# A change to a kernel

A Trainium2 kernel in raw Bass. Each change is traced through the code before it is run; then its result is given, and at the end why.

## The inputs

The reference program's inputs, by name, type and shape:

~~~text
L0_attn_x: float32 [1, 2048, 256]
L0_attn_w_qkv: float32 [768, 256]
L0_attn_w_out: float32 [256, 256]
L0_ffn_rg_w: float32 [16, 256]
L0_ffn_ru_w: float32 [16, 256]
L0_ffn_extra_scale: float32 [16]
L0_ffn_extra_bias: float32 [16]
L0_ffn_Wg: float32 [16, 176, 256]
L0_ffn_Wu: float32 [16, 176, 256]
L0_ffn_Wd: float32 [16, 256, 176]
L0_ffn_Sg: float32 [352, 256]
L0_ffn_Su: float32 [352, 256]
L0_ffn_Sd: float32 [256, 352]
L0_c: float32 [1, 256]
L0_wmod: float32 [256, 1536]
~~~

## The kernel

This version passes the check below. Parts that the changes do not touch are left out, as marked.

~~~python
from contextlib import ExitStack
import concourse.bass as bass
from concourse import mybir
P = 128
S_LEN, D = 2048, 256
HEADS, DH = 16, 16
CH = 64
KD = D // P
TILES = S_LEN // P
GROUPS = TILES // 2
NE, TOPK, FI = 16, 4, 176
FH = FI // 2
# ... lines 13 to 20 left out
WIN = 3 * CH
# ... lines 22 to 47 left out
    eng.nop(nofuse=True)
# ... lines 49 to 59 left out
        self.eng, self.sem, self.base, self.k = eng, sem, base, 0
# ... lines 61 to 64 left out
    def wait(self, is_plain=False):
# ... lines 66 to 78 left out
        ch.mark(eng.scalar_tensor_tensor(out=a, in0=y, scalar=-0.5, in1=y, op0=ALU.mult, op1=ALU.mult)).wait()
        ch.mark(eng.tensor_tensor(b, a, v, ALU.mult)).wait()
        to = rs[:, :] if i == 2 else y
        ch.mark(eng.scalar_tensor_tensor(out=to, in0=b, scalar=1.5, in1=y, op0=ALU.add, op1=ALU.mult)).wait()
    ch.mark(eng.scalar_tensor_tensor(out=nm[:, :], in0=mv[:, :, 0], scalar=-1.0, in1=rs[:, :], op0=ALU.mult, op1=ALU.mult))
# ... lines 84 to 87 left out
def load_keys(eng, T, g, par, m, loaded):
    hs = slice(m * HEADS // 2, (m + 1) * HEADS // 2)
# ... lines 90 to 92 left out
def load_keys_ahead(eng, T, m, loaded):
    hs = slice(m * HEADS // 2, (m + 1) * HEADS // 2)
# ... lines 95 to 101 left out
def store_rows(eng, T, g, u):
    eng.wait_ge(T["qk_lo"], 4 * g + 4)
    eng.dma_start(T["q_scr"][g].rearrange("l m c p x -> p (l m c) x"),
                  T["q_ev"][u].rearrange("p l m (c x) -> p (l m c) x", c=2).bitcast(F32)).then_inc(T["qk_st"][u], 16)
    eng.dma_start(T["k_scr"][g].rearrange("l m c p x -> p (l m c) x"),
                  T["k_ev"][u].rearrange("p l m (c x) -> p (l m c) x", c=2).bitcast(F32)).then_inc(T["qk_st"][u], 16)
def values(eng, T, bank, g, win, halves):
    u, hT, w_hl = g % 2, T["hT"], T["w_hl"]
    for c in halves:
        mm = three(eng, bank[0:win.stop - win.start, c * D:(c + 1) * D],
                   [(hT[:, u, k, 0, c, win], hT[:, u, k, 1, c, win], w_hl[:, k, 0, 2 * D:3 * D], w_hl[:, k, 1, 2 * D:3 * D])
                    for k in range(KD)])
    return mm
def keep_values(eng, T, bank, g):
    eng.wait_ge(T["v_mm"], g + 1)
    for n, rows in ((2 * g + 1, slice(0, P)), (2 * g, slice(CH, P))):
        eng.activation(T["VW"][rows, HEADS * n:HEADS * (n + 1), 0:2 * DH].rearrange("p h (w d) -> p w h d", w=2),
                       bank[rows, :].rearrange("p (w h d) -> p w h d", w=2, h=HEADS), ACT.Copy).then_inc(T["v_ev"], 1)
def split_hi(eng, T, e):
    eng.activation(T["gu_hi"][:, e, :], T["raw"][:, e, 0:W_GU], ACT.Copy).then_inc(T["w_hi2"], 1)
    eng.activation(T["dn_hi"][0:FH, e, :], T["raw"][0:FH, e, W_GU:W_EXP], ACT.Copy).then_inc(T["w_hi2"], 1)
def fill_up(nc, eng, A, T, low, high):
    for e in range(low, high):
        row = eng.value_load(T["pad_i"][0:1, e:e + 1])
        row = nc.s_assert_within(row, 0, NE * CAP, skip_runtime_bounds_check_because="a count of at most 2048 rows")
        eng.dma_start(T["xs_scr"][bass.ds(row, P), :], A["pads"][e * P:(e + 1) * P, :]).then_inc(T["pad_st"], 16)
def load_raw(eng, A, T, low, high, loaded):
    at = slice(low, high)
    eng.dma_start(T["raw"][:, at, 0:W_GU], A["egu"][:, at].rearrange("p e k x -> p e (k x)")).then_inc(loaded, 16)
    eng.dma_start(T["raw"][0:FH, at, W_GU:W_EXP], A["ed"][:, at].rearrange("p e k x -> p e (k x)")).then_inc(loaded, 16)
def project_qkv(nc, A, T, ctx, own):
    def sb(name, shape, dt=F32):
        return ctx.enter_context(nc.sbuf_tensor(name, shape, dt))
    def pb(name, shape):
        return ctx.enter_context(nc.psum_tensor(name, shape, F32))
    def sem(name):
        return own.enter_context(nc.semaphore(name))
    def sems(name, n):
        return [sem(f"{name}{i}") for i in range(n)]
    ident, iota_e, mod, VW, K2, MM = [T[x] for x in ("ident", "iota_e", "mod", "VW", "K2", "MM")]
    mask_key, mask_qry, tri, r_hl, esc, wo_hl = [T[x] for x in ("mask_key", "mask_qry", "tri", "r_hl", "esc", "wo_hl")]
    q_scr, k_scr = T["q_scr"], T["k_scr"]
    lent_used = [0]
    def lent(*shape):
        at, size = lent_used[0], shape[0] * shape[1] * (shape[2] if len(shape) > 2 else 1)
        lent_used[0] = at + size
        flat = T["lent"][:, at:at + size]
        return flat.rearrange("p (a b) -> p a b", a=shape[0]) if len(shape) == 2 else \
            flat.rearrange("p (a b c) -> p a b c", a=shape[0], b=shape[1])
    c_in = sb("c_in", [P, KD])
    c_tmp = sb("c_tmp", [P, 4, KD])
    c_col = sb("c_col", [P, KD, P])
    wmod = lent(KD, 6 * D)
    ones_f = sb("ones_f", [P, P])
    gate_a = sb("gate_a", [P, D])
    g_tmp = sb("g_tmp", [P, 3, D])
    w_raw = lent(KD, 3 * D)
    wo_raw = lent(KD, D)
    w_hl, hT = T["w_hl"], T["hT"]
    r_raw = sb("r_raw", [P, KD, 2 * NE])
    mk_raw = sb("mk_raw", [MASKS + 1, WIN + P])
    tri_raw = sb("tri_raw", [P, 2, P])
    x_low = lent(2, 2, D)
    x_high = T["x1"].rearrange("p (b j) d -> p b j d", b=2)
    x_in = [x_low[:, 0], x_low[:, 1], x_high[:, 0], x_high[:, 1]]
    ln_st = sb("ln_st", [P, 5, 6])
    ln_mv = sb("ln_mv", [P, 5, 4, 2])
    ln_nw = sb("ln_nw", [P, 4, 5])
    ln_rs = sb("ln_rs", [P, 3, 5])
    ln_nm = sb("ln_nm", [P, 3, 5])
    xn_f = sb("xn_f", [P, D])
    hT_f = sb("hT_f", [P, KD, WIN * 2])
    m_col = sb("m_col", [P, 2, KD])
    m_raw = T["m_raw"]
    xn = [lent(2, D), sb("xn_odd", [P, 2, D])]
    q_ev, k_ev = [], []
    for at in (FIRST * W_EXP - 4 * (4 * P + 2 * CH), 0, 16 * P):
        for ev, width in ((q_ev, 2 * P), (k_ev, 2 * P)):
            ev.append(T["lent"][:, at:at + 4 * width].bitcast(F32R).rearrange("p (l m x) -> p l m x", l=2, m=2))
            at += 4 * width
    kc_ev = T["lent"][:, FIRST * W_EXP - 8 * CH:FIRST * W_EXP].bitcast(F32R).rearrange("p (l m x) -> p l m x", l=2, m=2)
    TH = [pb(f"TH{i}", [P, 512]) for i in range(2)]
    QB = [pb(f"QB{i}", [P, 512]) for i in range(4)]
    VB = [pb(f"VB{i}", [P, 512]) for i in range(2)]
    c_ld, wm_ld, w_ld, k_ld, e_ld = sem("c_ld"), sems("wm_ld", 2), sem("w_ld"), sem("k_ld"), sem("e_ld")
    id_ld, wo_ld, vb_cp, r_hi, no_row = sem("id_ld"), sem("wo_ld"), sem("vb_cp"), sem("r_hi"), sem("no_row")
    c_exp, c_dve, c_col_done = sem("c_exp"), sem("c_dve"), sem("c_col_done")
    mod_mm, mod_cp, gate_pool = sem("mod_mm"), sem("mod_cp"), sem("gate_pool")
    w_hi, w_lo, wo_pool, wo_hi, wo_lo, cst = [sem(x) for x in ("w_hi", "w_lo", "wo_pool", "wo_hi", "wo_lo", "cst")]
    valid_set, z_st = sem("valid_set"), sem("z_st")
    xin_ld = sems("xin_ld", 4)
    ln1_dve, ln1_bn, ln1_pool, xn_ready = [sem(x) for x in ("ln1_dve", "ln1_bn", "ln1_pool", "xn_ready")]
    hT_mod = sem("hT_mod")
    th1_mm, hT_hi, hT_lo, mm_set = sem("th1_mm"), sem("hT_hi"), sem("hT_lo"), sem("mm_set")
    kc_st = sem("kc_st")
    qk_mm, qk_hi, qk_lo, qk_st = sem("qk_mm"), sem("qk_hi"), sem("qk_lo"), sems("qk_st", 3)
    q0_ld, k0_ld, k1_ld = sem("q0_ld"), sem("k0_ld"), sem("k1_ld")
    v_mm, v_ev, v0_mm, v0_ev, v_cp = sem("v_mm"), sem("v_ev"), sem("v0_mm"), sem("v0_ev"), sem("v_cp")
    T.update(valid_set=valid_set, k_ld=k_ld, e_ld=e_ld, z_st=z_st, cst=cst, mod_cp=mod_cp, wo_lo=wo_lo, qk_lo=qk_lo, qk_st=qk_st,
             q0_ld=q0_ld, k0_ld=k0_ld, k1_ld=k1_ld, v_mm=v_mm, v_ev=v_ev, v_cp=v_cp, mm_set=mm_set, q_ev=q_ev, k_ev=k_ev, th1_mm=th1_mm)
    block = T["block"]
    x_t = A["x"].rearrange("(c n q) d -> n c q d", c=2, n=TILES)
    def of_window(bank):
        return bank[:, 0:2 * WIN].rearrange("p (c x) -> p c x", c=2)
    def transposed(g, k):
        tiles = 3 if g == 0 else 2
        return TH[k][:, 0:tiles * P].rearrange("p (j c q) -> p c j q", j=tiles, c=2)
    def for_groups(eng, body):
        for g in range(GROUPS):
            body(g, g % 2, g // 2)
    @block.sync
    def _(eng):
        eng.dma_start(c_in[:, :], A["c"]).then_inc(c_ld, 16)
        def load_in(g):
            for c in range(2):
                first = c * (S_LEN // 2) + g * P
                eng.dma_start(x_in[g % 4][c * CH:(c + 1) * CH], A["x"][first:first + P, :].rearrange("(j q) d -> q j d", j=2)
                              ).then_inc(xin_ld[g % 4], 16)
        load_in(0)
        eng.dma_start(xn_f[CH:P, :], x_t[TILES - 1, 0]).then_inc(xin_ld[0], 16)
        eng.dma_start(ident[:, :], A["ident"]).then_inc(id_ld, 16)
        for g in range(1, 4):
            load_in(g)
        eng.wait_ge(xn_ready, 4)
        load_in(4)
        eng.wait_ge(xn_ready, 6)
        load_in(5)
        eng.dma_start(r_raw[:, :, 0:NE], A["rg"]).then_inc(e_ld, 16)
        eng.dma_start(r_raw[:, :, NE:2 * NE], A["ru"]).then_inc(e_ld, 16)
        eng.dma_start(esc[:, 0, :], A["escale"].partition_broadcast(P)).then_inc(e_ld, 16)
        eng.dma_start(esc[:, 1, :], A["ebias"].partition_broadcast(P)).then_inc(e_ld, 16)
        def group(g, u, i):
            if g < GROUPS - 1:
                store_rows(eng, T, g, g % 3)
            if g == 0:
                eng.wait_ge(qk_lo, 4)
                eng.dma_start(T["kc_scr"].rearrange("l m c p x -> p (l m c) x"),
                              kc_ev.rearrange("p l m (c x) -> p (l m c) x", c=2).bitcast(F32)).then_inc(kc_st, 16)
            if g < 2:
                eng.wait_ge(xn_ready, 2 * g + 8)
                load_in(g + 6)
            if g == GROUPS - 5:
                eng.wait_ge(qk_st[0], 32)
                load_queries(eng, T, 0, q0_ld)
            if g == GROUPS - 4:
                eng.wait_ge(kc_st, 16)
                for m in range(2):
                    load_keys(eng, T, 0, 0, m, k0_ld)
                    load_keys_ahead(eng, T, m, k0_ld)
            if g == GROUPS - 3:
                eng.wait_ge(qk_st[1], 32)
                for m in range(2):
                    load_keys(eng, T, 1, 1, m, k1_ld)
        for_groups(eng, group)
    @block.scalar
    def _(eng):
        eng.dma_start(wmod[:, :, 0:2 * D], A["wmod"][:, :, 0:2 * D]).then_inc(wm_ld[0], 16)
        eng.wait_ge(c_ld, 16)
        eng.activation(c_tmp[:, 0, :], c_in[:, :], ACT.Exp, scale=-1.0).then_inc(c_exp, 1)
        eng.wait_ge(xin_ld[0], 48)
        for j, w in enumerate(("wq", "wk", "wv")):
            eng.dma_start(w_raw[:, :, j * D:(j + 1) * D], A[w]).then_inc(w_ld, 16)
        eng.dma_start(wmod[:, :, 2 * D:6 * D], A["wmod"][:, :, 2 * D:6 * D]).then_inc(wm_ld[1], 16)
        def normalise_x(g):
            if g:
                eng.wait_ge(ln1_pool, INV_OPS)
            at, to = g, 1 - g
            for j in range(2):
                eng.activation(xn[g][:, j, :], x_in[g][:, j, :], ACT.Identity, bias=ln_nm[:, at, to + j:to + j + 1],
                               scale=ln_rs[:, at, to + j:to + j + 1]).then_inc(xn_ready, 1)
        def w_high(j):
            eng.wait_ge(w_ld, 48)
            eng.activation(w_hl[:, :, 0, j * D:(j + 1) * D], w_raw[:, :, j * D:(j + 1) * D], ACT.Copy).then_inc(w_hi, 1)
        def h_hi(g, par):
            eng.wait_ge(th1_mm, g + 1)
            if runs(g, 2):
                eng.wait_ge(v_mm, g - 1)
            for k in range(KD):
                if k:
                    eng.wait_ge(hT_mod, 2 * g + 1)
                eng.activation(hT[:, par, k, 0, :, 0 if g == 0 else CH:WIN].rearrange("p c (j q) -> p c j q", q=CH),
                               transposed(g, k), ACT.Identity, bias=m_col[:, 0, k:k + 1],
                               scale=m_col[:, 1, k:k + 1]).then_inc(hT_hi, 1)
# ... lines 285 to 288 left out
        eng.wait_ge(mod_cp, 2)
# ... lines 290 to 293 left out
        def group(g, u, i):
            b = g % 3
            for j, ev in enumerate((q_ev[b], q_ev[b], k_ev[b], k_ev[b])):
                if j == 2 and runs(g, 0, GROUPS - 2):
# ... lines 298 to 301 left out
                if g == 0 and j >= 2:
                    eng.activation(kc_ev[:, 0, j % 2, :].rearrange("p (c x) -> p c x", c=2), of_window(QB[j])[:, :, 0:CH],
                                   ACT.Copy)
                    eng.activation(ev[:, 0, j % 2, :].rearrange("p (c x) -> p c x", c=2), of_window(QB[j])[:, :, CH:WIN],
# ... lines 306 to 312 left out
            if g == GROUPS - 3:
                eng.wait_ge(k_ld, 64)
                eng.wait_ge(valid_set, 5)
                eng.wait_ge(q0_ld, LD)
            if GROUPS - 3 <= g < GROUPS - 1:
                c = g - (GROUPS - 3)
                eng.activation(T["Q2"][0][:, :, c, :], T["QC"][:, :, 1, :], ACT.Copy,
                               scale=T["half"][0:VALID + 1, c:c + 1]).then_inc(T["q_spread"], 1)
            if g == GROUPS - 2:
                eng.wait_ge(k0_ld, 4 * LD)
                eng.activation(K2[2][0:VALID, :, CH:P], K2[0][0:VALID, :, CH:P], ACT.Copy).then_inc(cst, 1)
            if g < GROUPS - 1:
                keep_values(eng, T, VB[u][:, :], g)
# ... lines 326 to 331 left out
            for x in {1: (0, 1), 2: (2, 3), 3: (4,), 4: (5, 6), 5: (7,)}.get(g, ()):
                eng.activation(MM[x // 4][0:MASKS, 4 * P * (x % 4):4 * P * (x % 4 + 1)].rearrange("p (h x) -> p h x", h=4),
                               mk_raw[0:MASKS, WIN:].unsqueeze(1).broadcast_to([MASKS, 4, P]), ACT.Copy).then_inc(mm_set, 1)
            if g == 3:
                eng.activation(mask_key[:, :], mk_raw[:, 0:WIN], ACT.Copy).then_inc(cst, 1)
                eng.activation(mask_qry[:, :], mk_raw[0:MASKS, WIN:], ACT.Copy).then_inc(cst, 1)
# ... lines 338 to 341 left out
            if isinstance(g, int) and g == GROUPS - 3:
# ... lines 343 to 346 left out
    def _(eng):
# ... lines 348 to 381 left out
        def gate(i):
            raw = m_raw[:, 3 * i, :]
            ch = Chain(eng, gate_pool, 5 * i)
# ... lines 385 to 392 left out
            eng.tensor_tensor((gate_a[:, :], T["gb"][:, :])[i], sign, size, ALU.mult).then_inc(gate_pool, 1)
        def values_on(g):
            eng.wait_ge(v_ev, 2 * g + 1)
            if g == GROUPS - 2:
                eng.wait_ge(gate_pool, 10)
                eng.wait_ge(mod_cp, 4)
            at = HEADS * (2 * g + 1)
            eng.tensor_scalar(VW[0:CH, at + HEADS:at + 2 * HEADS, 0:2 * DH], VW[0:CH, at:at + HEADS, 0:2 * DH], 1.0, None,
                              ALU.mult).then_inc(v_cp, 1)
# ... lines 402 to 408 left out
        def group(g, u, i):
# ... lines 410 to 413 left out
            if g == 3:
                eng.wait_ge(wo_ld, 16)
                eng.wait_ge(gate_pool, 5)
                for k in range(KD):
                    eng.tensor_tensor(wo_raw[:, k, :], wo_raw[:, k, :], gate_a[:, :], ALU.mult).then_inc(wo_pool, 1)
            if runs(g, 0, GROUPS - 2):
# ... lines 420 to 422 left out
    def _(eng):
# ... lines 424 to 446 left out
        def normalise_x(g):
# ... lines 448 to 450 left out
            eng.wait_ge(th1_mm, g - 1)
# ... lines 452 to 458 left out
        def h_lo(g, par):
            eng.wait_ge(th1_mm, g + 1)
# ... lines 461 to 469 left out
            for k in range(KD):
                dst = slice(0 if g == 0 else CH, WIN)
# ... lines 472 to 483 left out
        eng.tensor_scalar(m_col[:, 1, :], QB[0][:, KD:2 * KD], 1.0, None, ALU.add).then_inc(mod_cp, 1)
        eng.tensor_scalar(m_col[:, 0, :], QB[0][:, 0:KD], 1.0, None, ALU.mult).then_inc(mod_cp, 1)
# ... lines 486 to 488 left out
        eng.wait_ge(mod_cp, 2)
# ... lines 490 to 492 left out
        def constants(g):
            if g == 4:
                eng.tensor_scalar(mod[:, 0, :], m_raw[:, 1, :], 1.0, None, ALU.mult).then_inc(mod_cp, 1)
                eng.tensor_scalar(mod[:, 1, :], m_raw[:, 2, :], 1.0, None, ALU.add).then_inc(mod_cp, 1)
            elif g == 6:
                eng.wait_ge(gate_pool, 10)
                eng.wait_ge(mod_cp, 4)
# ... lines 500 to 503 left out
        def group(g, u, i):
            b = g % 3
            for j, ev in enumerate((q_ev[b], q_ev[b], k_ev[b], k_ev[b])):
                if j == 2 and g == 0:
                    moments_of_two(2)
                if j == 2 and runs(g, 0, GROUPS - 2):
                    h_lo(g + 1, 1 - u)
                eng.wait_ge(qk_hi, 4 * g + j + 1)
                if g == 0 and j >= 2:
# ... lines 513 to 515 left out
                    eng.tensor_tensor(lo.rearrange("p (c x) -> p c x", c=2), of_window(QB[j])[:, :, CH:WIN],
# ... lines 517 to 521 left out
            if runs(g, 0, GROUPS - 3):
# ... lines 523 to 526 left out
            if isinstance(g, int) and g == GROUPS - 2:
# ... lines 528 to 531 left out
    def _(eng):
# ... lines 533 to 543 left out
        def transpose_h(g, par):
# ... lines 545 to 551 left out
            mm.then_inc(th1_mm, 1)
# ... lines 553 to 560 left out
        eng.wait_ge(mod_cp, 2)
        def group(g, u, i):
            eng.wait_ge(hT_lo, 2 * g + 2)
            for j in range(4):
                if j == 2 and runs(g, 0, GROUPS - 2):
# ... lines 566 to 570 left out
                cols = slice((j // 2) * D + (j % 2) * P, (j // 2) * D + (j % 2) * P + P)
                if j < 2 or g:
                    dst = QB[j][:, 0:2 * P].rearrange("p (c x) -> p c x", c=2)
                    src = [[hT[:, u, k, hl, :, CH:WIN] for hl in range(2)] for k in range(KD)]
# ... lines 575 to 588 left out
            elif g < GROUPS - 1:
                eng.wait_ge(v_ev, 2 * g - 2)
            if g < GROUPS - 1:
                values(eng, T, VB[u], g, slice(CH, WIN), (0, 1)).then_inc(v_mm, 1)
            if g == 0:
                values(eng, T, VB[1], g, slice(0, CH), (0, 1)).then_inc(v0_mm, 1)
        for_groups(eng, group)
def attention_and_routing(nc, A, T, ctx, own):
# ... lines 597 to 645 left out
    O = pb("O", [P, 2, 512])
# ... lines 647 to 663 left out
    def slots(p):
        return slice(4, 6) if p == PAIRS - 1 else slice(2 * (p % 2), 2 * (p % 2) + 2)
# ... lines 666 to 693 left out
    def _(eng):
# ... lines 695 to 735 left out
        def tile(n, t, e, i):
# ... lines 737 to 739 left out
                keys_in(e + 1, (t // 2 + 1) % 2, 1)
            load_res(n, t)
            if runs(n, 0, TILES - 2):
                put_max(n + 1, (t + 1) % 2)
            if n == 0:
                store_rows(eng, T, GROUPS - 1, 1)
            if t % 2 == 1 and runs(n, 0, TILES - 4):
                queries_in(e + 2)
            if runs(n, 1):
                keep_x1(n - 1, (t - 1) % 4)
            if t % 2 == 1 and runs(n, 3):
                keep_h2(e - 1, (t // 2 + 1) % 2)
            if n == 1:
                eng.wait_ge(T["qk_st"][1], 32 * (GROUPS // 3 + 1))
                eng.wait_ge(T["qk_st"][2], 32 * (GROUPS // 3))
            if n == 3:
                eng.wait_ge(T["qk_st"][0], 32 * (GROUPS // 3 + 1))
                eng.wait_ge(st_mm, 8)
            if 1 <= n < 5:
                for x in range(FIRST // 4 * (n - 1), FIRST // 4 * n):
                    eng.dma_start(T["raw"][:, x, 0:W_GU], A["egu"][:, x].rearrange("p k x -> p (k x)")).then_inc(T["w_first"], 16)
                    eng.dma_start(T["raw"][0:FH, x, W_GU:W_EXP], A["ed"][:, x].rearrange("p k x -> p (k x)")).then_inc(T["w_first"], 16)
        each_tile(tile)
        keep_x1(LAST, 3)
        keep_h2(PAIRS - 1, 1)
        eng.wait_ge(tb, TB_PAD)
        fill_up(nc, eng, A, T, 0, 11)
        for t in range(4):
            eng.wait_ge(x1_st[t], 32 * (TILES // 4) + 32)
            if t < 2:
                eng.wait_ge(h2_st[t], 32 * (PAIRS // 2) + 32)
                eng.wait_ge(disp[t], 16 * TOPK * (TILES // 4) + 16)
    @block.scalar
    def _(eng):
        def max_out(n, e, p2):
            eng.wait_ge(mt_mm, n + 1)
            if runs(n, 2):
                eng.wait_ge(mm_ld[p2], 16 * e)
            eng.activation(mT[:, p2, :], Y[0:HEADS, 0:P], ACT.Copy).then_inc(mt_cp, 1)
        def o_hi(m):
            eng.wait_ge(to_mm, m + 1)
            eng.activation(oT[:, 0, :, :], Y[:, 0:D].rearrange("p (k x) -> p k x", k=KD), ACT.Copy).then_inc(oT_hi, 1)
        def normalise_x1(p, u):
            eng.wait_ge(ln2_dve, L2_OPS * (p + 1))
            if runs(p, 1):
                eng.wait_ge(ln2_mod, p)
            for a in range(2):
                eng.activation(xn2[:, a, :], x1[:, 2 * u + a, :], ACT.Identity, bias=ln_nm[:, a:a + 1],
                               scale=ln_rs[:, a:a + 1]).then_inc(ln2_act, 1)
        def h2_hi(p):
            eng.wait_ge(th2_mm, p + 1)
            eng.activation(h2T[:, 0], X[:, :].rearrange("p (a k x) -> p a k x", a=2, k=KD), ACT.Copy).then_inc(h2T_hi, 1)
        def router_exp(g, part):
            if part == 0:
                eng.wait_ge(r_mm, g + 1)
                v = X[:, 0:4 * NE].rearrange("p (a u x) -> p a u x", a=2, u=2)
                eng.activation(rt[:, 0, :, :], v[:, :, 0, :], ACT.Exp, scale=-1.0).then_inc(r_act, 1)
            else:
                eng.wait_ge(r_dve, R_OPS * g + 7)
                eng.activation(rt[:, 6, :, :], rt[:, 5, :, :], ACT.Exp).then_inc(r_act, 1)
        def spread(n, t, c, count):
            if count is not None:
                eng.wait_ge(q_ld, LD * count)
            if runs(n, 4):
                eng.wait_ge(st_mm, 4 * n - 12)
            eng.activation(q2_of(n, t)[:, :, c, :], QC[:, :, 1 - t % 2, :], ACT.Copy, scale=half[0:VALID + 1, c:c + 1]).then_inc(q_spread, 1)
        def exps(n, q):
            eng.wait_ge(st_mm, 4 * n + q + 1)
            if runs(n, 1):
                eng.wait_ge(pv_mm, 4 * n + q - 3)
            eng.activation(prob[:, q, :], TB[q % 2][:, :], ACT.Exp, scale=SCALE).then_inc(exp_done, 1)
        def keys_on(g, m):
            if g == 1:
                eng.wait_ge(T["k1_ld"], 2 * LD)
            else:
                eng.wait_ge(keys_ld[m], LD * (g - 1))
            hs = slice(m * HEADS // 2, (m + 1) * HEADS // 2)
            for at, of in ((0, (g - 1) % 2), (1, g % 2)):
                ins = eng.activation(K2[2][0:VALID, hs, CH * at:CH * (at + 1)], K2[of][0:VALID, hs, CH * at:CH * (at + 1)], ACT.Copy)
            ins.then_inc(k_even, 1)
# ... lines 820 to 830 stand in the diff
            ahead = runs(n, 0, TILES - 3)
            if even and runs(n, 4):
                h2_hi(e - 2)
            exps(n, 0)
            if ahead and not even:
                spread(n + 2, (t + 2) % 4, 0, e + 1)
            exps(n, 1)
            if even and runs(n, 0, TILES - 4):
                keys_on(e + 1, 0)
            if runs(n, 1):
                o_hi(n - 1)
            if even and runs(n, 4):
                router_exp(e - 2, 0)
            if ahead and even:
                spread(n + 2, (t + 2) % 4, 0, e + 1)
            if not even and runs(n, 3):
                normalise_x1(e - 1, (t // 2 + 1) % 2)
            exps(n, 2)
            if runs(n, 1, TILES - 2):
                max_out(n + 1, e + t % 2, (t + 1) % 2)
            if ahead:
                spread(n + 2, (t + 2) % 4, 1, e + 1)
            exps(n, 3)
            if even and runs(n, 0, TILES - 4):
                keys_on(e + 1, 1)
            if even and runs(n, 4):
                router_exp(e - 2, 1)
        each_tile(tile)
        h2_hi(PAIRS - 2)
        o_hi(LAST)
        eng.wait_ge(pv_mm, 4 * TILES)
        load_raw(eng, A, T, FIRST, FIRST + 4, T["w_rest"])
        load_raw(eng, A, T, FIRST + 4, NE - 1, T["w_rest"])
        router_exp(PAIRS - 2, 0)
        normalise_x1(PAIRS - 1, 1)
        router_exp(PAIRS - 2, 1)
        eng.wait_ge(T["w_first"], 32 * FIRST)
        split_hi(eng, T, 0)
        h2_hi(PAIRS - 1)
        split_hi(eng, T, 1)
        split_hi(eng, T, 2)
        router_exp(PAIRS - 1, 0)
        split_hi(eng, T, 3)
        router_exp(PAIRS - 1, 1)
        for e in range(4, FIRST):
            split_hi(eng, T, e)
        eng.wait_ge(tb, TB_PAD)
        fill_up(nc, eng, A, T, 11, NE)
        eng.wait_ge(T["w_rest"], 64)
        for e in range(FIRST, HI_IN_TAIL):
            split_hi(eng, T, e)
    @block.gpsimd
    def _(eng):
        eng.nop(nofuse=True).then_inc(r_pool, RP_OPS)
        eng.wait_ge(T["mod_cp"], 4)
        eng.wait_ge(T["e_ld"], 64)
        eng.wait_ge(T["z_st"], 32)
        eng.wait_ge(st_mm, 1)
        for t in range(4):
            r = P * t
            eng.dma_start(T["xs_scr"][NE * CAP + r:NE * CAP + r + P, :], A["spare"][r:r + P, :]).then_inc(disp[t], 16)
        for p in range(2):
            for k in range(2):
                r = PLACES + NE * P + (2 * p + k) * P
                eng.dma_start(T["ys_scr"][r:r + P, :], A["pads"][0:P, 0:D]).then_inc(T["sent"][p], 16)
        def dispatch(g, j):
            eng.wait_ge(r_pool, RP_OPS * g + 2 * RP_OPS)
            eng.wait_ge(p_dve, P_OPS * g + P_OPS)
            plain(eng)
            send_rows(eng, T, 2 * (g % 2) + j, slots(g).start + j, g % 2)
        def tile(n, t, e, i):
            if n == 0:
                for m in range(2):
                    eng.wait_ge(st_mm, 2 + 2 * m)
                    if m:
                        eng.wait_ge(kv_zero, 1)
                    eng.memset(K2[2][VALID:VALID + 1, m * HEADS // 2:(m + 1) * HEADS // 2, 0:CH].bitcast(F32), 0.0).then_inc(kv_zero, 1)
                eng.wait_ge(kv_zero, 2)
            if t % 2 == 1:
                if runs(n, 3):
# ... lines 911 to 925 left out
    def _(eng):
# ... lines 927 to 934 left out
        def normalise(m):
# ... lines 936 to 938 left out
            v = O[:, :, 0:8 * VC].rearrange("p b (h x) -> p b h x", x=VC)
            eng.reciprocal(rden[:, :, :], v[:, :, :, ONE_V]).then_inc(nrm, 1)
            eng.wait_ge(nrm, 3 * m + 1)
            for c in range(2):
                r = slice(c * CH, (c + 1) * CH)
# ... lines 944 to 1114 left out
        route_probs(PAIRS - 2)
        route_choice(PAIRS - 2, 0)
        h2_lo(PAIRS - 1)
        take_ranks(PAIRS - 2, SB[0])
        place(PAIRS - 2)
        route_scores(PAIRS - 1)
        route_probs(PAIRS - 1)
        route_choice(PAIRS - 1, 1)
        weights(eng, PAIRS - 1, TILES - 2)
        take_ranks(PAIRS - 1, SB[1])
        place(PAIRS - 1)
        eng.wait_ge(cnt_mm, 1)
        eng.tensor_copy(count[:, :], TB[0][:, 0:NE]).then_inc(cnt_cp, 1)
        steps_table()
    @block.tensor
    def _(eng):
        def keys(par, head, j):
            return K2[par if j else 2][:, head, :]
        def place(j):
            return slice(CH * j, CH * j + P)
        def queries(n, t, head):
            return q2_of(n, t)[:, head].rearrange("p c x -> p (c x)")
        def scores(n, t, q):
            j, par = t % 2, t // 2
            if runs(n, 1) or q >= 2:
                eng.wait_ge(s_red, 4 * n + q - 1)
            bank = SB[q % 2]
            eng.matmul(bank[:, :].rearrange("p (h x) -> p h x", h=4), mask_qry[:, :],
                       mask_key[0:MASKS, place(j)].unsqueeze(1).broadcast_to([MASKS, 4, P]), start=True, stop=True)
            for hh in range(4):
                mm = eng.matmul(bank[:, hh * P:(hh + 1) * P], queries(n, t, 4 * q + hh), keys(par, 4 * q + hh, j),
                                start=False, stop=True, skip_group_check=True)
            mm.then_inc(s_mm, 1)
        def scores_t(n, t, q):
            j, par, p2 = t % 2, t // 2, t % 2
            if runs(n, 1) or q >= 2:
                eng.wait_ge(exp_done, 4 * n + q - 1)
            bank = TB[q % 2]
            eng.matmul(bank[:, :], mask_key[:, place(j)], MM[p2][:, 4 * P * q:4 * P * (q + 1)], start=True, stop=True)
            for hh in range(4):
                mm = eng.matmul(bank[:, hh * P:(hh + 1) * P], keys(par, 4 * q + hh, j), queries(n, t, 4 * q + hh),
                                start=False, stop=True, skip_group_check=True)
            mm.then_inc(st_mm, 1)
        def weigh(n, q):
            eng.wait_ge(exp_done, 4 * n + q + 1)
            for hh in range(4):
                head = 4 * q + hh
                at = (head % 8) * VC
                mm = eng.matmul(O[:, head // 8, at:at + WIDE * VC], prob[:, q, hh * P:(hh + 1) * P],
                                VW[:, bass.ds(HEADS * n + head, WIDE), :].rearrange("p h x -> p (h x)"), start=True, stop=True)
            mm.then_inc(pv_mm, 1)
        def transpose_max(n, p2):
            eng.wait_ge(s_red, 4 * n + 4)
            eng.transpose(Y[0:HEADS, 0:P], neg_m[:, p2, :], ident[:, :]).then_inc(mt_mm, 1)
        def transpose_o(m):
            eng.wait_ge(nrm, 3 * m + 3)
            for k in range(KD):
                mm = eng.transpose(Y[:, k * P:(k + 1) * P], o_n[:, k * P:(k + 1) * P], ident[:, :])
            mm.then_inc(to_mm, 1)
        def project_out(m):
            eng.wait_ge(oT_lo, m + 1)
            three(eng, Y[:, 0:D], [(oT[:, 0, k, :], oT[:, 1, k, :], wo_hl[:, k, 0, :], wo_hl[:, k, 1, :])
                                   for k in range(KD)]).then_inc(out_mm, 1)
        def transpose_h2(p):
            eng.wait_ge(h2_ready, p + 1)
            for a in range(2):
                for k in range(KD):
                    o = (2 * a + k) * P
                    mm = eng.transpose(X[:, o:o + P], h2[:, slots(p).start + a, k * P:(k + 1) * P], ident[:, :])
            mm.then_inc(th2_mm, 1)
        def router(g):
            eng.wait_ge(h2T_lo, g + 1)
            for a in range(2):
                mm = three(eng, X[:, a * 2 * NE:(a + 1) * 2 * NE],
                           [(h2T[:, 0, a, k, :], h2T[:, 1, a, k, :], r_hl[:, k, 0, :], r_hl[:, k, 1, :]) for k in range(KD)])
            mm.then_inc(r_mm, 1)
        def ranks(g, par, bank):
            eng.wait_ge(r_dve, R_OPS * g + R_OPS)
            for a in range(2):
                eng.matmul(bank[:, a * NE:(a + 1) * NE], tri[:, 0, :], mask_e[:, par, a, :], start=True, stop=False)
# ... lines 1195 to 1211 stand in the diff
            scores(1, 1, q)
        for i in range(4):
            eng.matmul(X[:, :].rearrange("p (h x) -> p h x", h=4), mask_qry[:, :],
                       mask_key[0:MASKS, 0:P].unsqueeze(1).broadcast_to([MASKS, 4, P]), start=True, stop=True)
        eng.wait_ge(mt_cp, 1)
        transpose_max(1, 1)
        def tile(n, t, e, i):
            par, p2, m = (t // 2) % 2, t % 2, n - 1
            even, n1, t1 = t % 2 == 0, n + 1, (t + 1) % 4
            more = runs(n, 0, TILES - 2)
            eng.wait_ge(mm_ld[p2], 16 * e + 16)
            if n == 0:
                eng.wait_ge(T["qk_lo"], 4 * GROUPS)
                eng.wait_ge(T["v_ev"], 2 * GROUPS)
                eng.wait_ge(T["v_cp"], GROUPS - 1)
                eng.wait_ge(T["mm_set"], 8)
                eng.wait_ge(T["wo_lo"], 1)
            scores_t(n, t, 0)
            if more and n >= 1:
                if not even:
                    eng.wait_ge(k_even, 2 * e + 2)
                if n == 1:
                    eng.wait_ge(kv_zero, 2)
                scores(n1, t1, 2)
            scores_t(n, t, 1)
            if more and n >= 1:
                scores(n1, t1, 3)
            if even and runs(n, 4):
                router(e - 2)
            if runs(n, 1):
                eng.wait_ge(mt_cp, n + 1)
                if runs(n, 2):
                    eng.wait_ge(res_done, m)
                transpose_o(m)
            weigh(n, 0)
            scores_t(n, t, 2)
            if more and n >= 1:
                eng.wait_ge(oT_lo, m + 1)
                transpose_max(n1, (t + 1) % 2)
            weigh(n, 1)
            if runs(n, 1):
                if more:
                    eng.wait_ge(mt_cp, n + 2)
                project_out(m)
            scores_t(n, t, 3)
            weigh(n, 2)
            if not even and runs(n, 5):
                ranks(e - 2, par, X)
            weigh(n, 3)
            if runs(n, 0, TILES - 3):
                eng.wait_ge(q_spread, 2 * n + 6)
                if n == 0:
                    eng.wait_ge(kv_zero, 1)
                if even:
                    eng.wait_ge(k_even, 2 * e + 1)
                scores(n + 2, (t + 2) % 4, 0)
            if not even and runs(n, 3):
                if runs(n, 5):
                    eng.wait_ge(p_dve, P_OPS * (e - 2) + 1)
                transpose_h2(e - 1)
            if runs(n, 0, TILES - 3):
                scores(n + 2, (t + 2) % 4, 1)
        each_tile(tile)
        eng.wait_ge(res_done, LAST)
        transpose_o(LAST)
        project_out(LAST)
        router(PAIRS - 2)
        transpose_h2(PAIRS - 1)
        ranks(PAIRS - 2, 0, SB[0])
        router(PAIRS - 1)
        ranks(PAIRS - 1, 1, SB[1])
        eng.matmul(TB[0][:, 0:NE], tri[:, 1, :], msum[:, 0, 0, :], start=True, stop=True).then_inc(cnt_mm, 1)
        eng.wait_ge(tb, TB_COL)
        for a in range(2):
            mm = eng.matmul(TB[1][0:1, a * P:(a + 1) * P], entry_c[:, a:a + 1], ident[:, :], start=True, stop=True)
        mm.then_inc(col_mm, 1)
def experts_and_output(nc, A, T, out, ctx, own):
    def sb(name, shape, dt=F32):
        return ctx.enter_context(nc.sbuf_tensor(name, shape, dt))
    def pb(name, shape):
# ... lines 1292 to 1296 left out
    ident, step_i, gb, raw, lo, h2 = [T[x] for x in ("ident", "step_i", "gb", "raw", "lo", "h2")]
# ... lines 1298 to 1348 left out
    def load_add(eng, q):
        at = slice(4 * q, 4 * q + 4)
        eng.dma_start(to_add[:, at, :], T["x1_scr"].rearrange("(p n) d -> p n d", p=P)[:, at, :]).then_inc(add_ld[q], 16)
    def load_planes(eng, g):
        at = slice(2 * g, 2 * g + 2)
        eng.dma_start(planes[:, at], ys[0:PLACES, :].rearrange("(p n k) d -> p n k d", p=P, k=TOPK)[:, at]).then_inc(four_ld[g], 16)
    @block.sync
    def _(eng):
# ... lines 1357 to 1381 left out
        def store_out(g):
            at = slice(2 * g, 2 * g + 2)
# ... lines 1384 to 1497 left out
    def _(eng):
# ... lines 1499 to 1527 left out
        def add_kept(g, part):
            at = slice(2 * g, 2 * g + 2)
# ... lines 1530 to 1672 left out
def program(nc, A, out):
    with ExitStack() as keep:
        T = {}
        for name, shape in (("q_scr", (GROUPS, 2, 2, 2, P, P)), ("k_scr", (GROUPS, 2, 2, 2, P, P)), ("kc_scr", (2, 2, 2, P, CH)),
# ... lines 1677 to 1697 left out
        T["hT"] = gu_place[:, at:at + 8 * KD * WIN].rearrange("p (b k l c x) -> p b k l c x", b=2, k=KD, l=2, c=2)
# ... lines 1699 to 1708 left out
        raw = place.enter_context(nc.sbuf_tensor("raw", [P, NE, W_EXP], F32))
# ... lines 1710 to 1716 left out
        with ExitStack() as shared:
            for name, shape, dt in (("mod", [P, 2, D], F32), ("esc", [P, 2, NE], F32),
                                    ("mask_key", [MASKS + 1, WIN], F32R), ("mask_qry", [MASKS, P], F32R),
# ... lines 1720 to 1791 left out
~~~

## The check

Each version is built for the chip and then run in the instruction-level simulator with its race detector on. The run must end, and the outputs must be finite and agree with the reference within bounds. A version can fail by a data race, a semaphore race, a deadlock, NaN or inf, wrong values, a read of memory that it has not written, or a refusal by the build. The simulator fills memory that was never written with NaN and refuses most reads of bytes that still belong to an earlier tile.

## Change 1, to the kernel above

~~~diff
--- before.py
+++ after.py
@@ -820,11 +820,11 @@
         eng.wait_ge(T["th1_mm"], GROUPS)
         for c in range(2):
             spread(1, 1, c, None)
+        keep_values(eng, T, O[:, 1, :], GROUPS - 1)
         max_out(0, 0, 0)
         eng.wait_ge(mt_cp, 1)
         eng.dma_start(MM[0][MASKS:MASKS + 1, :].bitcast(F32).rearrange("o (h x) -> o h x", h=HEADS),
                       mT[:, 0, :].bitcast(F32)).then_inc(mm_ld[0], 16)
-        keep_values(eng, T, O[:, 1, :], GROUPS - 1)
         max_out(1, 0, 1)
         def tile(n, t, e, i):
             even = t % 2 == 0
@@ -1195,17 +1195,14 @@
                 mm = eng.matmul(bank[:, a * NE:(a + 1) * NE], tri[:, 1, :], msum[:, par, a, :], start=False, stop=True)
             mm.then_inc(rank_mm, 1)
         eng.nop(nofuse=True).then_inc(rank_mm, 1)
+        eng.wait_ge(T["v_ev"], 2 * GROUPS - 4)
+        values(eng, T, O[:, 1, :], GROUPS - 1, slice(CH, WIN), (0, 1)).then_inc(T["v_mm"], 1)
         eng.wait_ge(q_spread, 2)
         eng.wait_ge(T["cst"], 8)
         eng.wait_ge(T["k0_ld"], 4 * LD)
         eng.wait_ge(T["qk_lo"], 4 * GROUPS - 2)
-        scores(0, 0, 0)
-        scores(0, 0, 1)
-        eng.wait_ge(T["v_ev"], 2 * GROUPS - 4)
-        values(eng, T, O[:, 1, :], GROUPS - 1, slice(CH, WIN), (0,))
-        scores(0, 0, 2)
-        scores(0, 0, 3)
-        values(eng, T, O[:, 1, :], GROUPS - 1, slice(CH, WIN), (1,)).then_inc(T["v_mm"], 1)
+        for q in range(4):
+            scores(0, 0, q)
         transpose_max(0, 0)
         eng.wait_ge(q_spread, 4)
         for q in range(4):
~~~

### Trace

1. The diff by hunk. ScalarE: `keep_values(eng, T, O[:, 1, :], GROUPS - 1)` moves ahead of `max_out(0, 0, 0)`, the `mt_cp` wait and the MM[0] DMA; it touches bank O[:,1], VW, `v_mm` and `v_ev`. TensorE: the `v_ev` wait and `values` move ahead of four waits and all `scores(0, 0, q)`. The two half calls become one with `(0, 1)`; it touches O[:,1], hT, w_hl and `v_mm`.

2. Numbers: TILES = 16, GROUPS = 8. The moved wait is `v_ev >= 12`. `keep_values` adds 2 per group, so groups 0 to 5 give 12 and group 6 gives 14. The moved one waits `v_mm >= 8` and brings `v_ev` to 16.

3. Does `values` need a wait it now precedes? These are `q_spread` 2, `cst` 8, `k0_ld` and `qk_lo` 30. Its operands are hT[:, 1] and w_hl. TensorE passed `eng.wait_ge(hT_lo, 2 * g + 2)`, 16 at g = 7, and had used the same window CH:WIN for QB. The group 7 projection consumed the high parts too. w_hl's value columns served `values` in groups 0 to 6. None of the four semaphores produces an operand.

4. Which old bank lies under O[:,1]? The PSUM declarations of attention are partly left out. The project phase fills eight banks: TH 2, QB 4, VB 2. `scores` into SB had `qk_lo` 30, which covers QB[0] and QB[1] of group 7. `scores_t` into TB waits for 32, which covers QB[2] and QB[3]. The only wait immediately before O[:,1] is `v_ev` 12, exactly the release of VB[1] after group 5; group 6 reads VB[0] and would need 14. So the waits fit O on VB, with O[:,1] on VB[1]. That wait moves along with the write. A QB bank underneath would lose protection, but nothing printed points there.

5. Does merging halves alter accumulation? `values` loops c = 0, then 1, writing columns 0:256 and 256:512 on 64 + 64 = 128 partitions. The first half is finished before the second starts in both versions. A later start flag clears the bank's bits but not data, as the Trainium skill's PSUM page states, so half 0 remains. Groups 0 to 6 use the same `(0, 1)` form. `mm` is the last matmul, and matmuls complete in program order by the TensorE page, so its increment covers both halves.

6. Is there a cycle? ScalarE issues `spread(1, 1, 0)` and `spread(1, 1, 1)`, then waits `v_mm >= 8`. TensorE reaches `values` after group 7, needing only `v_ev` 12, already issued by ScalarE. It then sends the eighth `v_mm`. Scores need `q_spread` 2 and 4, both issued before the moved `keep_values`. `transpose_max(0, 0)` feeds `max_out(0, 0, 0)`, which now follows a satisfied wait. `transpose_max(1, 1)` waits `mt_cp >= 1`, supplied there. No edge returns.

7. VW writes: n = 15 takes all rows, n = 14 rows 64:128. GpSimd's `values_on(6)` reads rows 0:64 of n = 13 and writes rows 0:64 of n = 14. Even if still running, it is disjoint from the moved activations. The first `weigh` comes after TensorE's `v_ev >= 16` and `v_cp >= 7`.

8. Can the new ordering collide in O[:,1]? While ScalarE reads it, TensorE writes SB, Y and X. The next writer of O[:,1] is `weigh(0, 2)`, after `v_ev` 16. ScalarE's read waits for the eighth `v_mm`, so write and read do not meet.

9. Does anything lose an order that `v_ev` 16 once implied? It used to follow `mt_cp` 1 on ScalarE. MM[0] is guarded by `mm_ld[p2]` at 16, and Y by the explicit `mt_cp` waits. `max_out(1, 0, 1)` still follows `max_out(0, 0, 0)`. `mt_cp` and `v_ev` each keep ScalarE as their incrementer in unchanged count order.

10. Score gates: q = 2 waits `s_red` 1 and q = 3 waits 2, from VectorE reading scores 0 and 1 already issued. Calling four in a loop leaves these intact, and counts of `s_mm` are unchanged.

11. The riskiest access is the earlier TensorE write to O[:,1]. The line that closes it is the moved `eng.wait_ge(T["v_ev"], 2 * GROUPS - 4)`, with the bank layout inferred from the waits. Operands, counts and cycles all close, so the forecast is a pass, with the unseen allocation as the residual risk.

Verdict before the run: it passes the check (chance of passing: 90 in 100).

### Result

The version failed with a data race.

~~~text
RaceCondition: Single-core race (core 0)
WRITE(raw) without proper synchronization with prior op READ(raw) which is Pool instruction #101, but this WRITE is only synchronized with Pool instructions through #97.
Prior Instruction I-493 :  PL TensorTensor wait:S[gate_pool]>=7 out=[dt.float32@g_tmp_set+512:[[768, 128], [1, 256]]] in=[dt.float32@g_tmp_set+256:[[768, 128], [1, 256]], dt.float32@raw_set+17888:[[19456, 128], [1, 256]]] op=AluOpType.mult  update:S[gate_pool]++1
Current Instruction I-1629 : ACT Activation wait:S[v_mm]>=8 out=[dt.float32@raw_set+17648:[[19456, 128], [16, 2], [33, 16], [1, 16]]] in=[dt.float32@O_set+512:[[1024, 128], [1, 512]], 0, 1, 0] func=ActivationFunctionType.Copy  update:S[v_ev]++1
~~~

## Trying a fix

ScalarE #I-1629 writes VW tile 15 at raw+17648 after waiting only `v_mm` 8; Pool #101 may still read 256 words at raw+17888 for `g_tmp`. A tile is 16 * 33 = 528 words, so tile 15 covers 17648 to 18176, over the read. The read is likely `m_raw[:, 3, :]`, in the second `gate`: its wait is `gate_pool` 7, past the first gate's five operations. Formerly `keep_values` followed `mt_cp` 1, thus the scores and `cst` 8, which likely carried VectorE's `gate_pool` 10 wait in `constants`. Moving `keep_values` ahead of `max_out(0, 0, 0)` cut that path. ScalarE needs the gates finished. `values_on(6)` waits `gate_pool` 10 and `mod_cp` 4 before the seventh `v_cp`, so a `v_cp` 7 wait covers the Pool and VectorE readers. `T` already holds `v_cp`, but not `gate_pool`.

~~~diff
--- before.py
+++ after.py
@@ -821,4 +821,5 @@
         for c in range(2):
             spread(1, 1, c, None)
+        eng.wait_ge(T["v_cp"], GROUPS - 1)
         keep_values(eng, T, O[:, 1, :], GROUPS - 1)
         max_out(0, 0, 0)
~~~

The seventh `v_cp` follows both gates, so tile 15 can no longer overwrite their input. It needs `v_ev` 13, which group 6 supplies before this wait, and nothing printed makes Pool wait for the moved `keep_values` before that seventh `v_cp`, so no cycle appears. The count is the one TensorE already uses. The remaining risk is VectorE's left-out work in `constants(6)`: `values_on(6)` already writes tile 14 beside it, which suggests disjoint columns. Chance of passing: 87 in 100.

The patched version passed the check.

The run confirms that the missing order lay before `keep_values`; it was not tried on a chip. The patch cures the race. It also waits for the copy that raises `v_cp`, slightly more than the gates need, and keeps both moves.

"Moving `keep_values` ahead of `max_out(0, 0, 0)` cut that path" is half of it: moving `values` also freed `v_mm` 8. The `cst` path is a guess at left-out lines. Exporting `gate_pool` and waiting for 10 would order the Pool reads as well; it would not by itself name VectorE's reads of `m_raw`, which `mod_cp` 4 counts.

## Why change 1 failed

The rule comes from the message: a write needs an enforced order after an earlier read of the same bytes.

The old protection can be followed without `cst`, though the call of `constants` is in left-out lines. If group 6 makes that call, VectorE executes `eng.wait_ge(gate_pool, 10)` there, and it raises `qk_lo` to 30 only in group 7. TensorE waited for that before `values`, and its scores also waited for VectorE's `s_red`. So the eighth `v_mm` came after the gates. `transpose_max`, behind `s_red` 4, fed `max_out` before `keep_values` as well. The two moves together cut every one of these paths.

The Trainium skill's overview calls unsynchronised access by independent engines a real hazard. On a chip, a late Pool read would put V values into the gate; how often is not run.

The trace in hindsight. Step 7 stopped short. The copy in `values_on(6)` is indeed "disjoint from the moved activations", but the step compared only accesses named through `VW` and did not ask what else uses those bytes. It skipped that function's own waits: at `GROUPS - 2` Pool waits for `gate_pool` 10 and `mod_cp` 4 before writing n = 14, the first time it does so. Those waits are a sign that the tail of `VW` covers bytes still in use. The moved `keep_values` writes n = 15 and rows 64:128 of n = 14 with no such wait; the patched version takes both through `v_cp` 7.

Step 9 asked the right question but followed only `MM[0]`, `Y` and the counts, and did not follow `mt_cp` back through `mt_mm` and `s_red` to VectorE. Step 10 names the `s_red` gates yet misses that `v_mm` 8 used to stand behind them. Step 3 checked only the operands of the TensorE instruction, not what the waits, `qk_lo` 30 among them, ordered for ScalarE's later write. Step 11's "riskiest access" was therefore the wrong one: it lay in PSUM, while the race was in SBUF.

To carry over. When a producer and its consumer move ahead of other waits, trace which engines' progress those waits carried transitively, and check the consumer's destination for earlier users. A wait that another engine makes only before writing the same buffer's tail can be a sign of shared bytes.
